# A change to a kernel

A Trainium2 kernel in raw Bass. Each change is traced through the code before it is run; then its result is given, and at the end why.

## The inputs

From the reference program:

~~~python
kernel_name = 'mk_seq_postln_d1_jaxref_r8_c61703'
_drawn_inputs = setup_inputs
def setup_inputs(seed: int=0):
    np.random.seed(seed)
    _w = jnp.asarray
    def _L0_attn_setup():
        import jax, jax.numpy as jnp
        import numpy as np
        D_MODEL = 256
        N_HEADS = 16
        HEAD_DIM = D_MODEL // N_HEADS
        ROPE_THETA = 10000.0
        BATCH = 2
        SEQ_LEN = 256
        def _apply_rope(x):
            S = x.shape[2]
            inv_freq = 1.0 / ROPE_THETA ** (jnp.arange(0, HEAD_DIM, 2, dtype=jnp.float32) / HEAD_DIM)
            t = jnp.arange(S, dtype=jnp.float32)
            freqs = jnp.outer(t, inv_freq)
            cos = jnp.cos(freqs)
            sin = jnp.sin(freqs)
            x1 = x[..., 0::2]
            x2 = x[..., 1::2]
            rot = jnp.stack([x1 * cos - x2 * sin, x1 * sin + x2 * cos], axis=-1)
            return rot.reshape(x.shape)
        key = jax.random.key(seed)
        ks = jax.random.split(key, 5)
        scale = 1.0 / np.sqrt(D_MODEL)
        x = jax.random.normal(ks[0], (BATCH, SEQ_LEN, D_MODEL), dtype=jnp.float32)
        Wq = jax.random.normal(ks[1], (D_MODEL, D_MODEL), dtype=jnp.float32) * scale
        Wk = jax.random.normal(ks[2], (D_MODEL, D_MODEL), dtype=jnp.float32) * scale
        Wv = jax.random.normal(ks[3], (D_MODEL, D_MODEL), dtype=jnp.float32) * scale
        Wo = jax.random.normal(ks[4], (D_MODEL, D_MODEL), dtype=jnp.float32) * scale
        return {'x': x, 'Wq': Wq, 'Wk': Wk, 'Wv': Wv, 'Wo': Wo}
    _L0_attn_in = _L0_attn_setup()
    def _L0_ffn_setup():
        import jax, jax.numpy as jnp
        import numpy as np
        def _sparsify_2to4(h):
            B, S, I = h.shape
            g = h.reshape(B, S, I // 4, 4)
            a = jnp.abs(g)
            _, idx = jax.lax.top_k(a, 2)
            pos = jnp.arange(4)
            mask = (pos == idx[..., 0:1]) | (pos == idx[..., 1:2])
            return (g * mask.astype(g.dtype)).reshape(B, S, I)
        key = jax.random.key(seed)
        k1, k2, k3, k4 = jax.random.split(key, 4)
        B, S, H, I = (4, 256, 256, 1024)
        x = jax.random.normal(k1, (B, S, H), dtype=jnp.float32)
        w_gate = jax.random.normal(k2, (H, I), dtype=jnp.float32) / np.sqrt(H)
        w_up = jax.random.normal(k3, (H, I), dtype=jnp.float32) / np.sqrt(H)
        w_down = jax.random.normal(k4, (I, H), dtype=jnp.float32) / np.sqrt(I)
        return {'x': x, 'w_gate': w_gate, 'w_up': w_up, 'w_down': w_down}
    _L0_ffn_in = _L0_ffn_setup()
    _d = {'L0_attn_x': _L0_attn_in['x'], 'L0_attn_Wq': _L0_attn_in['Wq'], 'L0_attn_Wk': _L0_attn_in['Wk'], 'L0_attn_Wv': _L0_attn_in['Wv'], 'L0_attn_Wo': _L0_attn_in['Wo'], 'L0_ffn_w_gate': _L0_ffn_in['w_gate'], 'L0_ffn_w_up': _L0_ffn_in['w_up'], 'L0_ffn_w_down': _L0_ffn_in['w_down']}
    _x0 = _d['L0_attn_x']
    _d['L0_attn_x'] = jax.random.normal(jax.random.fold_in(jax.random.key(seed), 1), (8, 512, 256), dtype=_x0.dtype)
    del _x0
    return _d
def setup_inputs(seed=0):
    import zlib
    import numpy as np
    out = dict(_drawn_inputs(seed))
    spreads = {}
    factors = {}
    for name, (base, spread) in spreads.items():
        noise = np.random.default_rng([zlib.crc32(name.encode()), seed]).standard_normal(out[name].shape)
        drawn = base * np.exp(spread * noise) if base else spread * noise
        out[name] = jnp.asarray(drawn.astype(out[name].dtype))
    for name, factor in factors.items():
        out[name] = (out[name] * factor).astype(out[name].dtype)
    return out
~~~

## The kernel

This version passes the check below. Parts that the changes do not touch are left out, as marked.

~~~python
import itertools
from contextlib import ExitStack
import concourse.bass as bass
from concourse import mybir
f32 = mybir.dt.float32
f32r = mybir.dt.float32r
bf16 = mybir.dt.bfloat16
ALU = mybir.AluOpType
ACT = mybir.ActivationFunctionType
AX = mybir.AxisListType
P = 128
B, S, D = 8, 512, 256
H, DH = 16, 16
I = 1024
NT = S // P
NC = D // P
HH = H // 2
EPS = 1e-5
NEG = -1e30
G4 = 4
NG = H // G4
ROWS = 64
ROWS_MAX = 3 * DH
ROWS_EXP = 3 * DH + 2
SLOTS = 20
STEPS = 20
FILLS = 20
Q3, Q02, Q1 = range(3)
FILL_KIND = [(0, Q3), (0, Q02), (1, Q3), (1, Q02), (0, Q1)]
FILL_AT = -25
WTILE = [0, 2, 1, 3]
WIN = 3
FIRST = {Q3: 9, Q02: 2, Q1: 6}
MISC = [
    ("Wo", 1, 40), ("V", 0, -18), ("V", 1, -18), ("O", 0, 23), ("V", 2, -16), ("V", 3, -16), ("O", 1, 25), ("O", 2, 25),
    ("O", 3, 27), ("QK", 0, -51), ("QK", 1, -50), ("aT", 0, 32), ("aT", 1, 32), ("QK", 2, -46), ("nm", 0, -5),
    ("QK", 3, -43), ("Wo", 0, 39),
]
V_FIRST, V_LAST = 0, 3
PV_FIRST_AT, PV_REST_AT = 3, 6
ROPE_AT = [-50, -50, -49, -48, -48, -47, -45, -42, -41, -41, -40, -40]
HIGH_AT, LOW_AT = [-47, -45, -40, -39], [-46, -44, -38, -37]
HIGH_2_AT, LOW_2_AT = [-40, -39, -37, -36], [-39, -38, -36, -35]
SPLIT_AT = [-54, -53]
QUARTER_AT = [-33, -30, -25, -20]
FIRST_FILLS = 5
PROLOGUE = [
    ("QK", 0, 0), ("QK", 0, 1), ("QK", 0, 2), ("QK", 0, 3), ("R", 0, 0), ("R", 0, 1), ("R", 0, 2), ("R", 0, 3),
    ("C", 0, 0), ("C", 0, 1), ("F", 0, 0), ("QK", 1, 0), ("R", 0, 4), ("F", 0, 1), ("R", 0, 5), ("QK", 1, 1),
    ("F", 0, 2), ("R", 0, 6), ("F", 0, 3), ("R", 0, 7), ("F", 0, 4), ("H", 1, 0), ("QK", 1, 2), ("V", 0, 0), ("V", 0, 1),
    ("F", 0, 5), ("R", 0, 8), ("F", 0, 6), ("R", 0, 9), ("H", 1, 1), ("QK", 1, 3), ("F", 0, 7),
    ("R", 0, 10), ("F", 0, 8), ("R", 0, 11), ("F", 0, 9), ("V", 0, 2), ("V", 0, 3), ("H", 1, 2),
    ("F", 0, 10), ("R", 0, 12), ("F", 0, 11), ("R", 0, 13), ("H", 1, 3), ("F", 0, 12), ("R", 0, 14),
    ("F", 0, 13), ("R", 0, 15), *[("F", 0, f) for f in range(14, FILLS)], ("QK", 2, 0), ("nm", 0, 0),
    ("F", 1, 0), ("QK", 2, 1), ("F", 1, 1), ("F", 1, 2), ("QK", 2, 2), ("F", 1, 3), ("F", 1, 4), ("QK", 2, 3),
]
LOW_1_AFTER = [4, 8, 10]
PLACE_AT = [-4, -3]
LN_AT = [47, 48]
G_FROM, G_TO = 0, SLOTS * (B - 1) + 51
WARM_UP = 40
IDLE_AT, IDLE = [-31, -30, -26, -23, -18, -16, -11, -10, -6, -4, -2, -1], 2
X_AT = [-5, -3, 5, 9]
WEIGHTS_AT, X1_AT = -28, -18
SPLIT_W_AT = [-14, -13, -12, -11, -9, -8, -7, -6, -4, -3, -2, -1, 0, 0, 1, 1]
TILE_AT = [(part, k, at) for (k, part), at in zip(itertools.product(range(8), range(2)),
                                                  [2, 4, 5, 7, 8, 9, 10, 12, 13, 14, 20, 21, 25, 27, 32, 33])]
# ... lines 68 to 74 stand in the diff
        return None
    return SLOTS * b + next(at for o, n, at in MISC if (o, n) == (op, i))
def batch_at(g, at):
    b, r = divmod(g - at, SLOTS)
    return b if r == 0 and 0 <= b < B else None
def batches_of(g, op, i, later=0):
    return [b for b in range(B) if slot_of(op, b, i) == g - later]
def part_at(g, usual, second, later=0):
    return [(b, i) for b in range(2, B) for i in range(4) if SLOTS * b + (second if b == 2 else usual)[i] == g - later]
def misc_at(g):
    return [(op, b, i) for op, i, _ in MISC for b in batches_of(g, op, i)] + [
        ("X", B - 1, i) for i, at in enumerate(X_AT) if g == SLOTS * (B - 1) + at]
def last_at(g, table):
    return [n for n, at in enumerate(table) if g == SLOTS * (B - 1) + at]
def bank_uses():
    order = [x for x in PROLOGUE if x[0] not in "FH"] + [x for g in range(G_FROM, G_TO) for x in misc_at(g)]
    return {x: (n % 3, n // 3 + 1) for n, x in enumerate(order)}
USES = bank_uses()
def wait_apart(engine, spare, semaphore, value):
    engine.wait_ge(semaphore, value)
    if not isinstance(value, int):
        engine.sem_inc(spare, 1)
class Shared:
    def __init__(self, nc, ctx):
        def sb(name, shape, dt=f32):
            return ctx.enter_context(nc.sbuf_tensor(name, shape, dt))
        def sem(name):
            return ctx.enter_context(nc.semaphore(name))
        def stack(pair):
            flat = pair[:].rearrange("p l c k q -> p (l c k q)")
            return flat.rearrange("p (hh n) -> p hh n", n=S)
        self.nc = nc
        self.v_sb0 = sb("v_sb0", [P, NT, H, 32])
        self.qk_rot = sb("qk_rot", [P, NT, 2 * D])
        self.xT_sb = sb("xT_sb", [P, NC, S])
        self.qk_raw = sb("qk_raw", [P, 2, 2 * D])
        self.ident = sb("ident", [P, P])
        self.y_sb = sb("y_sb", [P, NT, D])
        self.gate, self.up = [sb(n, [P, 2, NC, NK, P], f32r) for n in ("w_gate_parts", "w_up_parts")]
        self.q_st0, self.k_st0 = stack(self.gate), stack(self.up)
        self.q_st1, self.k_st1 = [sb(n, [P, HH, S], f32r) for n in ("q_st1", "k_st1")]
        self.xh = [sb(f"xh{i}", [P, NC, S], f32r) for i in range(2)]
        self.xl = [sb(f"xl{i}", [P, NC, S], f32r) for i in range(2)]
        self.x1h_odd = sb("x1h_odd", [P, NC, S], f32r)
        self.part_h = sb("part_h", [P, 4, S], f32r)
        self.prob13 = sb("prob13", [P, 4, S])
        self.oT_sb0 = sb("oT_sb0", [P, NG, S])
        self.cos_sin = sb("cos_sin", [P, 2, S])
        self.mx_ps = ctx.enter_context(nc.psum_tensor("mx_ps", [P, 2, S], f32))
        self.ex_ps = ctx.enter_context(nc.psum_tensor("ex_ps", [P, 2, S], f32))
        self.pv_ps = ctx.enter_context(nc.psum_tensor("pv_ps", [P, S], f32))
        self.mi_ps = [ctx.enter_context(nc.psum_tensor(f"mi_ps{i}", [P, S], f32)) for i in range(3)]
        self.x1h = [self.xh[1][:], self.x1h_odd[:]]
        self.x1l = [t[:] for t in self.xl]
        self.h = [self.v_sb0[:].rearrange("p t h c -> p t (h c)"), self.qk_rot[:]]
        self.mag = [self.part_h[:].bitcast(f32), self.prob13[:]]
        halves = self.oT_sb0[:].rearrange("p g n -> p (g n)").bitcast(bf16).rearrange("p (a k n) -> p a k n", a=2, n=S)
        self.c_x, self.c_yz = halves[:, 0], halves[:, 1]
        self.c_st = self.cos_sin[:].rearrange("p g n -> p (g n)").bitcast(bf16).rearrange("p (k n) -> p k n", n=S)
        self.x1_out = sem("x1_out")
        self.weights_in = sem("ffn_weights_in")
        self.xr_in = sem("xr_in")
        self.w_parts = sem("w_parts")
        self.xt_done = sem("xt_done")
        self.xt_h = sem("xt_h")
        self.xt_l = sem("xt_l")
        self.g_done = sem("g_done")
        self.u_done = sem("u_done")
        self.silu_s = sem("silu_s")
        self.h_s = sem("h_s")
        self.mag_s = sem("mag_s")
        self.cmp_s = sem("cmp_s")
        self.hm_hs = sem("hm_hs")
        self.hm_ls = [sem(f"hm_ls{a}") for a in range(HALVES)]
        self.x_in = sem("x_in")
        self.hm_h0, self.hm_l0 = self.q_st1, self.k_st1
    def xr(self):
        return self.xh[0][:].rearrange("p c n -> p (c n)").rearrange("p (t d) -> p t d", d=D).bitcast(f32)
    def raw_weights(self):
        gate, up = [h.rearrange("p (c n) m -> p c (n m)", c=NC) for h in (self.part_h[:].bitcast(f32), self.qk_rot[:])]
# ... lines 155 to 176 left out
    def compare(self, dve, b, a, q):
        nc, h, c_yz, cmp_s = self.nc, self.h[a], self.c_yz, self.cmp_s
        base = CMP * (HALVES * b + a)
        tok = slice(0, S)
        if q == 0:
            dve.wait_ge(self.mag_s, NK * b + 4 * a + 4)
            if not (isinstance(b, int) and b == 0 and a == 0):
                dve.wait_ge(cmp_s, base)
            self.compare_firsts(a, tok)
        elif q == 1:
            self.compare_rest(dve, a, tok, base)
        elif q == 2:
            self.count_and_keep(dve, tok, base)
        else:
            dve.wait_ge(cmp_s, base + 10)
            for r in range(2):
                nc.vector.tensor_tensor(h[:, 2 * r:2 * r + 2, :], h[:, 2 * r:2 * r + 2, :],
                                        c_yz[:, 2 * r:2 * r + 2, :], ALU.mult).then_inc(cmp_s, 1)
def attention_phase(nc, x, xT, wqkvT, woT, cos, sin, ffn_weights, q_parts, k_parts, x1, shared):
    ctx = ExitStack()
    with ctx:
# ... lines 198 to 225 left out
        ones = shared.y_sb[0:2, 0:2, :].rearrange("p t d -> p (t d)")
# ... lines 227 to 234 left out
        y_sb = shared.y_sb
# ... lines 236 to 366 left out
        def _(sp):
# ... lines 368 to 407 left out
            def load_x(b):
# ... lines 409 to 412 left out
                sp.dma_start(y_sb[:], x[b].rearrange("(t p) d -> p t d", p=P)).then_inc(x_in, 16)
            def store_x1(b):
                sp.wait_ge(ln, NT * (b + 1))
                sp.dma_start(x1[b].rearrange("(t p) d -> p t d", p=P), y_sb[:]).then_inc(x1_out, 16)
# ... lines 417 to 436 left out
            for g in range(G_FROM, G_TO):
                for b, i in part_at(g, LOW_AT, LOW_2_AT, later=1):
                    spill_part(b, i)
                for j in range(NG):
                    for b in range(2, B):
                        if g == SLOTS * b + QUARTER_AT[j]:
# ... lines 443 to 449 left out
                if g == SLOTS * (B - 1) + WEIGHTS_AT:
                    load_ffn_weights()
                if g == SLOTS * (B - 1) + X1_AT:
                    load_xr(0)
                if g == SLOTS * (B - 1) + X_AT[1] + 1:
                    load_xr(1)
        @block.gpsimd
        def _(pool):
# ... lines 458 to 530 left out
            for g in range(G_FROM, G_TO):
# ... lines 532 to 538 left out
                if 0 <= g < SLOTS * B:
                    mask(g // SLOTS, g % SLOTS)
                if (b := batch_at(g, LN_POOL_AT)) is not None and b < B - 1:
                    layer_norm(b)
                if g == SLOTS * (B - 1) + HIGH_HM_AT + 1:
                    first_low_hm()
        @block.scalar
        def _(act):
# ... lines 547 to 647 left out
            def apply_norm(b, u):
                act.wait_ge(rs, LN_PER * (b + 1))
                for t in (2 * u, 2 * u + 1):
                    nc.scalar.activation(y_sb[:, t, :], y_sb[:, t, :], ACT.Identity, bias=mrstd[:, t:t + 1],
# ... lines 652 to 700 left out
            for g in range(G_FROM, G_TO):
                if 0 <= g < SLOTS * B:
                    exp_step(g // SLOTS, g % SLOTS)
# ... lines 704 to 728 left out
                if g == SLOTS * (B - 1) + HIGH_HM_AT:
# ... lines 730 to 734 left out
        def _(dve):
# ... lines 736 to 817 left out
            def residual(b, u):
                wait_made(dve, "Wo", b, u)
                dve.wait_ge(x_in, 16 * (b + 1))
                y = y_sb[:, 2 * u:2 * u + 2, :]
                nc.vector.tensor_tensor(y, bank_of("Wo", b, u)[:].rearrange("p (t d) -> p t d", t=2), y,
                                        ALU.add).then_inc(evacuated("Wo", b, u), 1)
            def statistics(b, u):
# ... lines 825 to 827 left out
                for t in (2 * u, 2 * u + 1):
                    nc.vector.bn_stats(stats[:, t, :], y_sb[:, t, :]).then_inc(stat, 1)
# ... lines 830 to 837 left out
                part, c = divmod(j, NC)
                pair = (shared.gate, shared.up)[w]
                high, low = [pair[:, i, c, 4 * a:4 * a + 4, :] for i in range(2)]
                raw = shared.raw_weights()[w].rearrange("p c (a q j) -> p c a j q", a=HALVES, j=4)[:, c, a]
                if n == 0:
                    dve.wait_ge(shared.weights_in, 4 * 16)
                dve.wait_ge(ex_done, STEPS * (B - 2) + 5 * (j + 1))
                if part == 0:
                    last = nc.vector.tensor_copy(high, raw)
                else:
                    dve.wait_ge(shared.w_parts, n - 7)
                    last = nc.vector.tensor_tensor(low, raw, high.bitcast(f32), ALU.subtract)
                last.then_inc(shared.w_parts, 1)
            def low_x1(i):
                dve.wait_ge(shared.xt_h, i + 1)
                nc.vector.tensor_tensor(shared.x1l[i // NC][:, i % NC, :], bank_of("X", B - 1, i)[:],
                                        shared.x1h[i // NC][:, i % NC, :].bitcast(f32),
                                        ALU.subtract).then_inc(evacuated("X", B - 1, i), 1)
                dve.sem_inc(shared.xt_l, 1)
            def first_silu(k):
                dve.wait_ge(shared.silu_s, k + 1)
                if k == 0:
                    dve.wait_ge(pv_done, PV_PER * (B - 1))
                elif k == 4:
                    dve.wait_ge(shared.w_parts, 16)
                nc.vector.scalar_tensor_tensor(shared.h[k // 4][:, k % 4, :], tanh_sb[:], 1.0, tile_banks(k)[:, 0, :],
                                               ALU.add, ALU.mult).then_inc(gu_s, 1)
            def first_product(k):
                out = shared.h[k // 4][:, k % 4, :]
                dve.wait_ge(gu_s, k + 1)
                dve.wait_ge(shared.u_done, k + 1)
                nc.vector.scalar_tensor_tensor(out, out, 0.5, tile_banks(k)[:, 1, :], ALU.mult,
                                               ALU.mult).then_inc(shared.h_s, 1)
            for op, b, i in PROLOGUE:
                if op == "QK" and b == 0:
                    for k in range(3):
                        rope_op(dve, nc.vector, b, 3 * i + k)
                    if i == NT - 1:
                        for half in range(2):
                            repeat_last_heads(half)
                elif op == "R":
                    stack_replica(i)
                elif op == "F":
                    block_max(b, i)
                elif op == "nm":
                    negate_max(b)
                    low_nm(b)
            for g in range(G_FROM, G_TO):
                b, f = divmod(g - FILL_AT, SLOTS)
                if 0 <= b < B:
                    block_max(b, f)
                if (b := batch_at(g, -6)) is not None and b > 0:
                    negate_max(b)
                for b, i in part_at(g, LOW_AT, LOW_2_AT):
                    low_part(b, i)
                for b in batches_of(g, "nm", 0, later=1):
                    low_nm(b)
                for t in range(NT):
                    for b in batches_of(g, "O", t, later=1):
                        normalise(b, t)
                for c in range(NC):
                    for b in batches_of(g, "aT", c, later=1):
                        low_aT(b, c)
                for u in range(2):
                    for b in batches_of(g, "Wo", u, later=1):
                        if b < B - 1:
                            residual(b, u)
                            statistics(b, u)
                if (b := batch_at(g, 42)) is not None and b < B - 1:
                    mean_and_variance(b)
                for n in last_at(g, SPLIT_W_AT):
                    split_ffn_weight(n)
                for i in last_at(g - 1, X_AT):
                    low_x1(i)
                for n in last_at(g - 1, [at for _, _, at in TILE_AT]):
                    part, k, _ = TILE_AT[n]
                    (first_silu, first_product)[part](k)
                for q in last_at(g, COMPARE_AT):
                    if q == 0:
                        for t in range(NT):
# ... lines 918 to 925 stand in the diff
                bank, use = USES[op, b, i]
                if use > 1:
                    pe.wait_ge(mi_ev[bank], use - 1)
                return mi_ps[bank]
            def three_terms(out, lh, ll, rh, rl):
                terms = [(a, r, c) for c in range(NC) for a, r in ((lh, rh), (lh, rl), (ll, rh))]
                for n, (a, r, c) in enumerate(terms):
                    last = nc.tensor.matmul(out, a(c), r(c), start=n == 0, stop=n == len(terms) - 1)
                return last
            def project_qk(b, t):
                out = start_bank("QK", b, t)
                if t == 0:
                    pe.wait_ge(x_split, 2 * (b + 1))
                    if b == 0:
                        pe.wait_ge(w_low, 1)
                tok, par = slice(P * t, P * t + P), b % 2
                if b == 0:
                    three_terms(out[:], lambda c: xh[par][:, c, tok], lambda c: xl[par][:, c, tok],
                                lambda c: wqkv_h[:, c, 0:2 * D], lambda c: wqkv_l[:, c, 0:2 * D]).then_inc(
                                    made("QK", b, t), 1)
                else:
                    a, odd = divmod(t, 2)
                    features = slice(D * a + odd, D * a + D, 2)
                    three_terms(out[:], lambda c: wqkv_h[:, c, features], lambda c: wqkv_l[:, c, features],
                                lambda c: xh[par][:, c, :], lambda c: xl[par][:, c, :]).then_inc(made("QK", b, t), 1)
            def project_v(b, t):
                out = start_bank("V", b, t)
                if b == 0 and t == V_FIRST:
                    pe.wait_ge(w_low, 2)
                tok, par = slice(P * t, P * t + P), b % 2
                three_terms(out[:, 0:D], lambda c: xh[par][:, c, tok], lambda c: xl[par][:, c, tok],
                            lambda c: wqkv_h[:, c, 2 * D:], lambda c: wqkv_l[:, c, 2 * D:]).then_inc(
                                made("V", b, t), 1)
            def transpose_table(i):
                out = start_bank("C", 0, i)
                pe.wait_ge(tables, i + 1)
                for t in range(NT):
                    last = nc.tensor.transpose(out[:, P * t:P * t + P],
                                               table_rows[:, i, t].rearrange("p h i -> p (h i)"), ident[:])
                last.then_inc(made("C", 0, i), 1)
            def replicate(i):
                hh, a = divmod(i, 2)
                out = start_bank("R", 0, i)
                if i == 0:
                    pe.wait_ge(fourfold_s, NT - 1)
                    pe.wait_ge(fourfold_d, 1)
                elif i == HH:
                    pe.wait_ge(fourfold_d, 2)
                at = P * (HH * a + hh)
                for t in range(NT):
                    last = nc.tensor.transpose(out[:, P * t:P * t + P], fourfold[t][:, at:at + P], ident[:])
                last.then_inc(made("R", 0, i), 1)
            def transpose_maxima(b):
                out = start_bank("nm", b, 0)
                pe.wait_ge(nm, b + 1)
                for w, t in enumerate(WTILE):
                    last = nc.tensor.transpose(out[0:H, P * t:P * t + P], nmax[:, :, w], ident[:])
                last.then_inc(made("nm", b, 0), 1)
            def output_heads(b, t):
                out = start_bank("O", b, t)
                if t == 0:
                    pe.wait_ge(oT_ev, NG * (b + 1))
                for j in range(NG):
                    last = nc.tensor.transpose(out[:, P * j:P * j + P], oT_sb[b % 2][:, j, P * t:P * t + P], ident[:])
                last.then_inc(made("O", b, t), 1)
            def output_transposes(b, c):
                out = start_bank("aT", b, c)
                if c == 0:
                    for t in range(NT):
                        wait_evacuated(pe, "O", b, t)
                for t in range(NT):
                    last = nc.tensor.transpose(out[:, P * t:P * t + P], attn[:, t, P * c:P * c + P], ident[:])
                last.then_inc(made("aT", b, c), 1)
            def output_product(b, u):
                out = start_bank("Wo", b, u)
                if u == 0:
                    for c in range(NC):
                        wait_evacuated(pe, "aT", b, c)
                    if b == 0:
                        pe.wait_ge(w_low, 3)
# ... lines 1006 to 1158 left out
            for g in range(G_FROM, G_TO):
                b, f = divmod(g - FILL_AT, SLOTS)
# ... lines 1161 to 1163 left out
                if 0 <= g < SLOTS * B:
                    score_step(g // SLOTS, g % SLOTS)
# ... lines 1166 to 1183 left out
DOWN_AFTER = {5: (0,), 6: (1,), 7: (2, 3)}
XT_AFTER = {1: 0, 5: 1}
def ffn_phase(nc, x1, out, shared):
    ctx = ExitStack()
    with ctx:
# ... lines 1189 to 1201 left out
        y_sb = [shared.xT_sb[:].rearrange("p c (t d) -> p (c t) d", d=D), shared.y_sb[:]]
# ... lines 1203 to 1240 left out
        def down_bank(b, t):
            if isinstance(b, int) and b == B - 1:
# ... lines 1243 to 1246 left out
        def _(sp):
# ... lines 1248 to 1250 left out
            def load_y(b, par):
                sp.dma_start(y_sb[par], x1[b].rearrange("(t p) d -> p t d", p=P)).then_inc(y_in, 16)
            def iteration(b, par, X=True, Dn=True):
                if Dn and not (isinstance(b, int) and b == B - 1):
# ... lines 1255 to 1258 left out
                if Dn:
                    if isinstance(b, int) and b == B - 1:
# ... lines 1261 to 1264 left out
                    sp.dma_start(out[b].rearrange("(t p) d -> p t d", p=P), y_sb[par]).then_inc(y_out, 16)
# ... lines 1266 to 1270 left out
            sp.dma_start(x1[B - 1].rearrange("(t p) d -> p t d", p=P), shared.y_sb[:]).then_inc(shared.x1_out, 16)
# ... lines 1272 to 1277 left out
                iteration(b, b % 2, X=False)
        @block.gpsimd
        def _(pool):
            nc.gpsimd.memset(mhalf[:], -0.5).then_inc(const_s, 1)
            pool.wait_ge(const_s, 1)
            def low_hm(b, par):
                pool.wait_ge(hm_hs, HIGHS * b + 2)
                nc.gpsimd.tensor_tensor(hm_l[par][:, 0:4, :], h[0][:], hm_h[par][:, 0:4, :].bitcast(f32),
                                        ALU.subtract).then_inc(hm_ls[0], 1)
            def deviation(b, par):
                wait_apart(pool, spare_pool, mv, NT * (b + 1))
                nc.gpsimd.tensor_scalar(vare[:], meanvar[par][:, :, 1], EPS, None, ALU.add).then_inc(rs, 1)
                wait_apart(pool, spare_pool, rs, LN_STEPS * b + 1)
                nc.gpsimd.tensor_tensor(rstd[par][:], vare[:], mhalf[:], ALU.pow).then_inc(rs, 1)
                wait_apart(pool, spare_pool, rs, LN_STEPS * b + 2)
                nc.gpsimd.tensor_tensor(mrstd[par][:], meanvar[par][:, :, 0], rstd[par][:], ALU.mult).then_inc(rs, 1)
                wait_apart(pool, spare_pool, rs, LN_STEPS * b + 3)
                nc.gpsimd.tensor_scalar(mrstd[par][:], mrstd[par][:], -1.0, None, ALU.mult).then_inc(rs, 1)
            pool.wait_ge(x1_mv, NT)
            nc.gpsimd.tensor_scalar(vare[:], meanvar[1][:, :, 1], EPS, None, ALU.add).then_inc(x1_rs, 1)
            pool.wait_ge(x1_rs, 1)
            nc.gpsimd.tensor_tensor(rstd[1][:], vare[:], mhalf[:], ALU.pow).then_inc(x1_rs, 1)
            pool.wait_ge(x1_rs, 2)
            nc.gpsimd.tensor_tensor(mrstd[1][:], meanvar[1][:, :, 0], rstd[1][:], ALU.mult).then_inc(x1_rs, 1)
            pool.wait_ge(x1_rs, 3)
            nc.gpsimd.tensor_scalar(mrstd[1][:], mrstd[1][:], -1.0, None, ALU.mult).then_inc(x1_rs, 1)
            with pool.Fori(0, 3) as i:
                low_hm(2 * i + 1, 1)
                deviation(2 * i, 0)
                low_hm(2 * i + 2, 0)
                deviation(2 * i + 1, 1)
            low_hm(7, 1)
            deviation(6, 0)
            deviation(7, 1)
        @block.scalar
        def _(act):
            raw = shared.raw_weights()
            def high_down(a):
                nc.scalar.activation(wd_h[:, 4 * a:4 * a + 4, :].rearrange("p k d -> p (k d)"), raw[2 + a],
                                     ACT.Copy).then_inc(w_high, 1)
            def high_x(b, c, par):
                act.wait_ge(xt_done, NC * b + c + 1)
                nc.scalar.activation(xh[par][:, c, :], x_ps[:], ACT.Copy).then_inc(xt_h, 1)
            def silu(b, k):
                act.wait_ge(g_done, NK * b + k + 1)
                if not (isinstance(b, int) and b == 0 and k < 2):
                    act.wait_ge(h_s, NK * b + k - 1)
                nc.scalar.activation(g_sb[:, k % 2, :], g_ps[k % 2], ACT.Silu).then_inc(silu_s, 1)
            def magnitude(b, k):
                a = k // 4
                act.wait_ge(h_s, NK * b + k + 1)
                if k % 4 == 0 and not (isinstance(b, int) and b == 0):
                    act.wait_ge(cmp_s, CMP * (HALVES * (b - 1) + a) + 3)
                nc.scalar.activation(mag[a][:, k % 4, :], h[a][:, k % 4, :], ACT.Abs).then_inc(mag_s, 1)
            def high_hm(b, a, par):
                for r in range(2):
                    act.wait_ge(cmp_s, CMP * (HALVES * b + a) + 11 + r)
                    nc.scalar.activation(hm_h[par][:, 4 * a + 2 * r:4 * a + 2 * r + 2, :], h[a][:, 2 * r:2 * r + 2, :],
                                         ACT.Copy).then_inc(hm_hs, 1)
            def last_high_hm(b, par):
                for u in range(2):
                    tok = slice(D * u, D * u + D)
                    act.wait_ge(cmp_s, CMP * (HALVES * b + 1) + LAST_CMP * (u + 1))
                    nc.scalar.activation(hm_h[par][:, 4:NK, tok], h[1][:, :, tok], ACT.Copy).then_inc(hm_hs, 1)
            def apply_norm(b, par, tiles=range(NT)):
                act.wait_ge(rs, LN_STEPS * (b + 1))
                for t in tiles:
                    nc.scalar.activation(y_sb[par][:, t, :], y_sb[par][:, t, :], ACT.Identity, bias=mrstd[par][:, t:t + 1],
                                         scale=rstd[par][:, t:t + 1]).then_inc(ln, 1)
            def apply_last_norm():
                y = shared.y_sb
                act.wait_ge(x1_rs, 4)
                for t in range(NT):
                    nc.scalar.activation(y[:, t, :], y[:, t, :], ACT.Identity, bias=mrstd[1][:, t:t + 1],
                                         scale=rstd[1][:, t:t + 1]).then_inc(x1_ln, 1)
            def iteration(b, par, G=True, X=True, Dn=True, norm=True):
                if G:
                    for k in range(NK):
                        silu(b + 1, k)
                        if k > 0:
# ... lines 1358 to 1365 stand in the diff
                            high_x(b + 2, XT_AFTER[k], par)
                        if k == 3 and Dn:
                            high_hm(b, 1, par)
# ... lines 1369 to 1374 stand in the diff
            iteration(0, 0, norm=False)
            with act.Fori(0, 2) as i:
                iteration(2 * i + 1, 1)
                iteration(2 * i + 2, 0)
            iteration(5, 1)
            iteration(6, 0, X=False)
            iteration(7, 1, G=False, X=False)
            apply_norm(7, 1, range(0, NT, 2))
        @block.vector
        def _(dve):
            raw = shared.raw_weights()
            def last_residual():
                y = shared.y_sb
                dve.wait_ge(shared.x_in, 16 * B)
                for u in range(2):
# ... lines 1390 to 1395 stand in the diff
                for t in range(NT):
                    dve.wait_ge(x1_stat, t + 1)
                    nc.vector.bn_aggr(meanvar[1][:, t, :], stats[:, t, :]).then_inc(x1_mv, 1)
            def low_down(a):
                dve.wait_ge(w_high, 1 + a)
                nc.vector.tensor_tensor(wd_l[:, 4 * a:4 * a + 4, :].rearrange("p k d -> p (k d)"), raw[2 + a],
                                        wd_h[:, 4 * a:4 * a + 4, :].rearrange("p k d -> p (k d)").bitcast(f32),
                                        ALU.subtract).then_inc(w_low, 1)
            def low_x(b, c, par):
                dve.wait_ge(xt_h, NC * b + c + 1)
                nc.vector.tensor_tensor(xl[par][:, c, :], x_ps[:], xh[par][:, c, :].bitcast(f32),
                                        ALU.subtract).then_inc(xt_l, 1)
            def product(b, k):
                dve.wait_ge(silu_s, NK * b + k + 1)
                dve.wait_ge(u_done, NK * b + k + 1)
                if k % 4 == 0 and not (isinstance(b, int) and b == 0):
# ... lines 1412 to 1418 stand in the diff
                    dve.wait_ge(mag_s, NK * (b + 1))
# ... lines 1420 to 1425 stand in the diff
            def last_low_hm(b, par, u):
                tok = slice(D * u, D * u + D)
                dve.wait_ge(hm_hs, HIGHS * b + 3 + u)
                nc.vector.tensor_tensor(hm_l[par][:, 4:NK, tok], h[1][:, :, tok],
                                        hm_h[par][:, 4:NK, tok].bitcast(f32), ALU.subtract).then_inc(hm_ls[1], 1)
            def low_hm(b, par):
                for r in range(2):
                    k = 4 + 2 * r
                    dve.wait_ge(hm_hs, HIGHS * b + 3 + r)
                    nc.vector.tensor_tensor(hm_l[par][:, k:k + 2, :], h[1][:, 2 * r:2 * r + 2, :],
                                            hm_h[par][:, k:k + 2, :].bitcast(f32), ALU.subtract).then_inc(hm_ls[1], 1)
            def residual(b, t, par):
                dve.wait_ge(d_done, NT * b + t + 1)
                if t == 0:
                    dve.wait_ge(y_in, 16 * (b + 1))
                nc.vector.tensor_tensor(y_sb[par][:, t, :], down_bank(b, t)[:, 0:D], y_sb[par][:, t, :], ALU.add).then_inc(res, 1)
            def statistics(b, t, par):
                dve.wait_ge(res, NT * b + t + 1)
                nc.vector.bn_stats(stats[:, t, :], y_sb[par][:, t, :]).then_inc(stat, 1)
            def mean_and_variance(b, par):
                for n in range(NT):
                    wait_apart(dve, spare_dve, stat, NT * b + n + 1)
                    nc.vector.bn_aggr(meanvar[par][:, n, :], stats[:, n, :]).then_inc(mv, 1)
            def residual_and_statistics(b, t, par):
                residual(b, t, par)
                if t:
                    statistics(b, t - 1, par)
                if t == NT - 1:
                    statistics(b, t, par)
                    mean_and_variance(b, par)
            def last_apply_norm(b, par, t):
                dve.wait_ge(rs, LN_STEPS * b + 2)
                nc.vector.tensor_scalar(y_sb[par][:, t, :], y_sb[par][:, t, :], meanvar[par][:, t, 0:1],
                                        rstd[par][:, t:t + 1], ALU.subtract, ALU.mult).then_inc(ln_dve, 1)
            def iteration(b, par, G=True, X=True, Dn=True):
                if G:
                    for k in range(NK):
                        if k == 4 and Dn:
                            low_hm(b, par)
# ... lines 1465 to 1492 stand in the diff
                iteration(2 * i + 2, 0)
            iteration(5, 1)
            iteration(6, 0, X=False)
            iteration(7, 1, G=False, X=False)
        @block.tensor
        def _(pe):
            def project(b, k, par):
                first = isinstance(b, int) and b == 0 and k < 2
                if k == 0:
                    pe.wait_ge(xt_l, NC * (b + 1))
                for dst, wh, wl, read, inc in ((g_ps, wg_h, wg_l, silu_s, g_done), (u_ps, wu_h, wu_l, h_s, u_done)):
                    if not first:
                        pe.wait_ge(read, NK * b + k - 1)
                    n = 0
                    for c in range(NC):
                        for w, xx in ((wh, xh), (wh, xl), (wl, xh)):
                            last = nc.tensor.matmul(dst[k % 2], w[:, c, k, :], xx[par][:, c, :],
                                                    start=n == 0, stop=n == 3 * NC - 1)
                            n += 1
                    last.then_inc(inc, 1)
            def down_last(b, par):
                def terms(tiles, ks, pairs, first=False, last=False):
                    for t in tiles:
                        tok = slice(P * t, P * t + P)
                        todo = [(hm, w, k) for k in ks for hm, w in pairs]
                        for n, (hm, w, k) in enumerate(todo):
                            product = nc.tensor.matmul(down_bank(b, t)[:, 0:D], hm[par][:, k, tok], w[:, k, :],
                                                       start=first and n == 0, stop=last and n == len(todo) - 1)
                        if last:
                            product.then_inc(d_done, 1)
                high = ((hm_h, wd_h), (hm_h, wd_l))
                low = ((hm_l, wd_h),)
                pe.wait_ge(h_s, NK * (b + 1))
                pe.wait_ge(hm_hs, HIGHS * b + 2)
                terms(range(NT), range(4), high, first=True)
                pe.wait_ge(hm_ls[0], b + 1)
                terms(range(NT), range(4), low)
                for u in range(2):
                    tiles = (2 * u, 2 * u + 1)
                    pe.wait_ge(hm_hs, HIGHS * b + 3 + u)
                    terms(tiles, range(4, NK), high)
                    pe.wait_ge(hm_ls[1], 2 * b + 1 + u)
                    terms(tiles, range(4, NK), low, last=True)
            def down(b, t, par):
                if t == 0:
                    pe.wait_ge(x1_res, 2)
                    pe.wait_ge(w_low, 2)
                    for a in range(HALVES):
                        pe.wait_ge(hm_ls[a], (1 + a) * (b + 1))
                if t >= 2:
                    pe.wait_ge(res, NT * b + t - 1)
                tok = slice(P * t, P * t + P)
                n = 0
                for k in range(NK):
                    for hm, w in ((hm_h, wd_h), (hm_h, wd_l), (hm_l, wd_h)):
                        last = nc.tensor.matmul(d_ps[t % 2][:, 0:D], hm[par][:, k, tok], w[:, k, :],
                                                start=n == 0, stop=n == 3 * NK - 1)
                        n += 1
                last.then_inc(d_done, 1)
            def transpose_x(b, c):
                if c == 0:
                    pe.wait_ge(xr_in, 16 * (b + 1))
                pe.wait_ge(xt_l, NC * b + c)
                for t in range(NT):
                    last = nc.tensor.transpose(x_ps[:, P * t:P * t + P], xr[:, t, P * c:P * c + P], ident[:])
                last.then_inc(xt_done, 1)
            def iteration(b, par, G=True, X=True, Dn=True):
                if G:
                    for k in range(NK):
                        project(b + 1, k, 1 - par)
                        if X and k in XT_AFTER:
                            transpose_x(b + 2, XT_AFTER[k])
                        if Dn and k in DOWN_AFTER:
                            for t in DOWN_AFTER[k]:
                                down(b, t, par)
                else:
                    down_last(b, par)
            with pe.Fori(0, 3) as i:
                iteration(2 * i, 0)
                iteration(2 * i + 1, 1)
# ... lines 1573 to 1581 left out
        shared = Shared(nc, ctx)
# ... lines 1583 to 1612 left out
~~~

## The check

Each version is built for the chip and then run in the instruction-level simulator with its race detector on. The run must end, and the outputs must be finite and agree with the reference within bounds. A version can fail by a data race, a semaphore race, a deadlock, NaN or inf, wrong values, a read of memory that it has not written, or a refusal by the build. The simulator fills memory that was never written with NaN and refuses most reads of bytes that still belong to an earlier tile.

## Change 1, to the kernel above

~~~diff
--- before.py
+++ after.py
@@ -68,7 +68,6 @@
 LATE = 5
 MAGNITUDE_AT = [6, 9, 11, 14, 34, 34, 35, 35]
 COMPARE_AT = [15, 16, 17, 18]
-SECOND_COMPARE_AT = 37
 LN_POOL_AT, HIGH_HM_AT = 44, 20
 def slot_of(op, b, i):
     if (op, b, i) in PROLOGUE:
@@ -918,8 +917,6 @@
                             wait_made(dve, "O", B - 2, t)
                         dve.wait_ge(rope, 3 * NT * B)
                     shared.compare(dve, 0, 0, q)
-                if g == SLOTS * (B - 1) + SECOND_COMPARE_AT:
-                    shared.compare(dve, 0, 1, 0)
         @block.tensor
         def _(pe):
             def start_bank(op, b, i):
@@ -1358,8 +1355,6 @@
                             magnitude(b + 1, k - 1)
                         if not norm and k in (1, 2):
                             high_down(k - 1)
-                        if not norm and k == 6:
-                            apply_last_norm()
                         if norm and k == 2:
                             apply_norm(b - 1, 1 - par)
                         if X and k in XT_AFTER:
@@ -1369,6 +1364,8 @@
                         if k == 7:
                             magnitude(b + 1, 7)
                             high_hm(b + 1, 0, 1 - par)
+                            if not norm:
+                                apply_last_norm()
                 else:
                     last_high_hm(b, par)
                     apply_norm(b - 1, 1 - par)
@@ -1390,6 +1387,8 @@
                     half = y[:, 2 * u:2 * u + 2, :]
                     nc.vector.tensor_tensor(half, last_wo[u][:].rearrange("p (t d) -> p t d", t=2), half,
                                             ALU.add).then_inc(x1_res, 1)
+            def last_statistics():
+                y = shared.y_sb
                 for t in range(NT):
                     dve.wait_ge(x1_res, t // 2 + 1)
                     nc.vector.bn_stats(stats[:, t, :], y[:, t, :]).then_inc(x1_stat, 1)
@@ -1412,7 +1411,7 @@
                     dve.wait_ge(hm_ls[k // 4], (1 + k // 4) * b)
                 nc.vector.tensor_tensor(h[k // 4][:, k % 4, :], u_ps[k % 2], g_sb[:, k % 2, :],
                                         ALU.mult).then_inc(h_s, 1)
-            def last_compare(b, u):
+            def last_compare(b, u, between):
                 base = CMP * (HALVES * b + 1) + LAST_CMP * u
                 tok = slice(D * u, D * u + D)
                 if u == 0:
@@ -1420,6 +1419,7 @@
                 dve.wait_ge(cmp_s, base)
                 shared.compare_firsts(1, tok)
                 shared.compare_rest(dve, 1, tok, base)
+                between()
                 shared.count_and_keep(dve, tok, base)
                 dve.wait_ge(cmp_s, base + 10)
                 nc.vector.tensor_tensor(h[1][:, :, tok], h[1][:, :, tok], shared.c_yz[:, :, tok], ALU.mult).then_inc(cmp_s, 1)
@@ -1465,28 +1465,34 @@
                         product(b + 1, k)
                         if isinstance(b, int) and b == 0 and k in (1, 2):
                             low_down(k - 1)
-                        if isinstance(b, int) and b == 0 and k == 3:
+                        if isinstance(b, int) and b == 0 and k == 4:
                             last_residual()
+                        if isinstance(b, int) and b == 0 and k == 6:
+                            last_statistics()
                         if X and k in XT_AFTER:
                             low_x(b + 2, XT_AFTER[k], par)
                         if k < 3 and Dn:
                             shared.compare(dve, b, 1, k + 1)
                         if k >= 4:
                             shared.compare(dve, b + 1, 0, k - 4)
-                        if Dn and k in DOWN_AFTER:
+                        if Dn and k in DOWN_AFTER and not (k == 7 and isinstance(b, int) and b + 1 == B - 1):
                             for t in DOWN_AFTER[k]:
                                 residual_and_statistics(b, t, par)
                     if not (isinstance(b, int) and b + 1 == B - 1):
                         shared.compare(dve, b + 1, 1, 0)
                 else:
-                    last_compare(b, 0)
-                    last_compare(b, 1)
-                    for u in range(2):
-                        last_low_hm(b, par, u)
-                    for t in range(NT):
+                    last_compare(b, 0, lambda: None)
+                    last_compare(b, 1, lambda: last_low_hm(b, par, 0))
+                    last_low_hm(b, par, 1)
+                    for t in range(2):
+                        residual_and_statistics(b, t, par)
+                    for t in DOWN_AFTER[7]:
+                        residual_and_statistics(b - 1, t, 1 - par)
+                    for t in (2, 3):
                         residual_and_statistics(b, t, par)
                     for t in range(1, NT, 2):
                         last_apply_norm(b, par, t)
+            shared.compare(dve, 0, 1, 0)
             iteration(0, 0)
             with dve.Fori(0, 2) as i:
                 iteration(2 * i + 1, 1)
~~~

### Trace

1. The diff, in order.
 - `SECOND_COMPARE_AT` is deleted, and with it the attention-phase call `shared.compare(dve, 0, 1, 0)` (reads `mag[1]`, waits `mag_s`, `cmp_s`).
 - ScalarE: `apply_last_norm()` moves from k == 6 to k == 7, behind `high_hm(b + 1, 0, 1 - par)` (`shared.y_sb`, `x1_rs`, `x1_ln`).
 - `last_residual` is split; the bn_stats and bn_aggr loops become `last_statistics` (`stats`, `meanvar[1]`, `x1_stat`, `x1_mv`).
 - `last_compare` takes a callback that runs between `compare_rest` and `count_and_keep`.
 - VectorE: `last_residual` goes to k == 4, `last_statistics` to k == 6.
 - VectorE: batch 6's residuals for t = 2, 3 leave k == 7 and go into the last iteration, between batch 7's t = 1 and t = 2 (`d_done`, `res`, `stats`, `stat`, `mv`).
 - VectorE: `last_low_hm(b, par, 0)` becomes the callback of the second `last_compare`.
 - VectorE: `shared.compare(dve, 0, 1, 0)` is issued before `iteration(0, 0)`.

2. Moved compare. It waits `mag_s` >= 8 and `cmp_s` >= CMP. `MAGNITUDE_AT` has eight entries, the last at 35, all issued in the attention phase; the four quarters of `compare(0, 0, q)` are at 15 to 18. Its follower `compare(dve, 0, 1, 1)` is at k = 0 of iteration 0, still behind it on the same queue. Does ScalarE need it early? `magnitude(1, 4)` waits `CMP * 1 + 3`: this call brings `cmp_s` to `CMP * 1 + 2`, and its follower at k = 0 gives the third increment, ahead of `product(1, 4)` on the same queue. The move closes.

3. `last_residual` at k == 4. The wait that depends on it is `pe.wait_ge(x1_res, 2)` in `down(0, 0)`, issued after `project(1, 5)`. VectorE's `product(1, 4)` needs only `project(1, 4)`, which TensorE issues before. Both `x1_res` increments follow without needing `down`. No cycle there.

4. `last_statistics` at k == 6. It uses `stats`, as do the ordinary residuals. At k = 5, `residual_and_statistics(0, 0)` performs only a residual, because `if t:` is false. At k = 6 `last_statistics` is issued before `residual_and_statistics(0, 1)`, whose `statistics(0, 0)` is the first ordinary write of `stats`. The Trainium skill gives VectorE's queue as strict FIFO, so the aggregation's reads are issued ahead of that overwrite; what orders the two is `compare(1, 0, 2)` between them, whose `count_and_keep` waits `cmp_s` for increments of VectorE instructions issued after the aggregation. The k = 5 residual also waits `y_in` >= 16; the line that issues the first `load_y` is left out, so its position against the x1 store cannot be shown here.

5. `apply_last_norm` at k == 7. It waits `x1_rs` >= 4, which Pool produces after `x1_mv` = 4 from k == 6. ScalarE's preceding `high_hm(1, 0)` waits `compare(1, 0, 3)`, which VectorE issues at its k = 7 after `product(1, 7)`, and that needs `silu(1, 7)`, earlier on ScalarE. Could Pool overwrite `rstd[1]` too early? `deviation(1, 1)` stands behind `low_hm(2, 0)`, whose `hm_hs` wait needs `high_hm(2, 0)`, issued by ScalarE after the norm in FIFO order. That closes.

6. Callback. With u = 1 `last_low_hm(7, 1, 0)` waits `HIGHS * 7 + 3`, supplied by `last_high_hm` at u = 0 once `cmp_s` reaches `CMP * 15 + LAST_CMP`. The first `last_compare` ends with that value. It reads `h[1]` over tokens 0 to 255, while the second compare handles 256 to 511. No cycle.

7. The `res` count under the new residual order. Each `residual` ends in `.then_inc(res, 1)`, and only VectorE performs it. Batches 0 to 5 give 24. In `iteration(6, 0)` the call has G true: batch 6's t = 0 after k = 5 and t = 1 after k = 6 bring `res` to 26. At k = 7 the new test is false, since b + 1 == 7, so t = 2 and t = 3 are skipped. TensorE's `down(6, 2)` waits 25 and `down(6, 3)` waits 26, so both run, and `d_done` reaches 28.

8. Last iteration, b = 7. Does the first residual get its input? It waits `d_done` >= 29. `down_last` needs `hm_hs` and `hm_ls`, which steps 5 and 6 show being supplied, and gives 29 and 30 from its first pair of tiles. `residual(7, 0)` therefore runs and `res` becomes 27; with t = 0 there is no statistic.

9. Next call, `residual_and_statistics(7, 1, 1)`. `residual(7, 1)` waits `d_done` >= 30 and makes `res` 28. Then `if t:` calls `statistics(7, 0, 1)`, whose line is `dve.wait_ge(res, NT * b + t + 1)`: 4 * 7 + 0 + 1 = 29. The value is 28. The two missing increments belong to `residual(6, 2)` and `residual(6, 3)`, which are the next instructions on the very same queue, behind this wait. Could any other engine raise `res`? The printed increments of `res` are all in `residual`; the x1 path uses `x1_res`. In the earlier order batch 6 had given 28 and tile (7, 0) gave 29, so the constants agree with a count starting at zero. VectorE stops here.

10. Consequences. `mv` stays short of 28, Pool's `deviation(6, 0)` never starts, ScalarE's `apply_norm(6, ...)` never passes its `rs` wait, and the outputs of batches 6 and 7 are never stored. Had the wait passed, `statistics(7, 0)` would also have written `stats[:, 0]` before batch 6's aggregation read it, but execution does not come that far.

11. Weighing. The moves in iteration 0 close on the printed lines, apart from the unseen first `load_y`, which would itself only produce a hang. The stop in step 9 is certain on every schedule: VectorE waits for `res` = 29 with 28 attainable. The forecast is a deadlock in the last FFN iteration.

Verdict before the run: it deadlocks (chance of passing: 3 in 100).

### Result

The version deadlocked.

~~~text
DeadlockException: Deadlock detected!
simulate(): machine quiescent with 31 timeline(s) still parked — deadlock:
  core 0 I-7309: parked on SemWait { wait: SyncWait { sync_type: semaphore, id: 183, ant_name: Some("f_ln"), wait_mode: sem_ge_imm, wait_value: Some(28), wait_reg: None }, receive_overhead_ns: 0 }
  core 0 I-7391: parked on SemWait { wait: SyncWait { sync_type: semaphore, id: 181, ant_name: Some("f_mv"), wait_mode: sem_ge_imm, wait_value: Some(28), wait_reg: None }, receive_overhead_ns: 35 }
  core 0 I-7821: parked on SemWait { wait: SyncWait { sync_type: semaphore, id: 182, ant_name: Some("f_rs"), wait_mode: sem_ge_imm, wait_value: Some(28), wait_reg: None }, receive_overhead_ns: 8 }
[cut]
~~~

## Trying a fix

Step 9 found it; step 10 gives the parked waits: `f_mv`, `f_rs` and `f_ln`, each at 28, are batch 6's aggregation, deviation and norm counts (message cut). Batch 6's deferred tiles must precede batch 7's first tile, which restores both the `res` count and the `stats` order.

~~~diff
--- before.py
+++ after.py
@@ -1485,9 +1485,7 @@
                     last_compare(b, 1, lambda: last_low_hm(b, par, 0))
                     last_low_hm(b, par, 1)
-                    for t in range(2):
-                        residual_and_statistics(b, t, par)
                     for t in DOWN_AFTER[7]:
                         residual_and_statistics(b - 1, t, 1 - par)
-                    for t in (2, 3):
+                    for t in range(NT):
                         residual_and_statistics(b, t, par)
                     for t in range(1, NT, 2):
~~~

Batch 6 now brings `res` to 28 and aggregates `stats` before batch 7, whose `statistics(7, 0)` finds 29 or more. `down_last` opens all four tiles without a `res` wait, and in the passing order nothing put batch 6's last residuals before it either, so its banks are likely separate from `d_ps`. The remaining risk is a race in a left-out line that the deadlock hid; the parked batch-6 waits show that earlier batches ran. Chance of passing: 90 in 100.

The patched version passed the check.

The run confirms the order in the simulator, not on a chip. It cures the fault by restoring `res` and `stats` order. It gives up batch 7's tiles 0 and 1 ahead of batch 6's last two; the postponement past both `last_compare` calls stays. Dropping the new test at k == 7 together with the `DOWN_AFTER[7]` loop in the last iteration would restore the earlier order too, undoing that; dropping the test alone would run those two residuals twice. The forecast's "likely separate" banks rest partly on the left-out lines of `down_bank`.

## Why change 1 failed

A cumulative wait counts increments, not the tile that gave them, so an increment postponed behind the wait on the same queue cannot satisfy it. The rule comes from the code. Before the change `residual(6, 2)` and `residual(6, 3)` stood at k == 7 of `iteration(6, 0)`, ahead of every `res` wait of batch 7. The printed part of the message does not include VectorE's own wait for `res`; the code and the count in step 9 give it. A chip would hang too; the Trainium skill's page on debugging hangs names unsatisfiable semaphore waits as a cause.

The trace in hindsight. The forecast of the trace was right, and step 9 decided it.

Step 3 is false in "needs only `project(1, 4)`": `product(1, 4)` also waits `silu_s` and `hm_ls[1]` >= (1 + 1) * 1 = 2. The latter comes from `low_hm(0, 0)`, issued just before it at k == 4, so the conclusion stands.

Step 8 claims too much in "which steps 5 and 6 show being supplied": neither step traces `hm_hs` >= `HIGHS * 7 + 2` or `hm_ls[0]` >= 8. They come from `high_hm(7, 0, 1)` at k == 7 of `iteration(6, 0)` and from Pool's `low_hm(7, 1)`, which stands ahead of `deviation(6, 0)`, so the conclusion stands.

Step 11's "would itself only produce a hang" is a guess about the left-out `load_y` lines. The patched version, with the same iteration 0, shows no failure there in the simulator.

Step 10's second fault, `stats[:, 0]` overwritten before batch 6's aggregation, was never reached in a run; the patched version does not have it.

To carry over. When work of one batch is postponed past work of the next on a queue whose waits use cumulative counts such as `NT * b + t + 1`, recount the semaphore at every wait on it from the old place of the work on, those of the postponed work included. A wait may come up short, or be met by increments of the other batch.
